# A change to a kernel

A Trainium2 kernel in raw Bass. Each change is traced through the code before it is run; then its result is given, and at the end why.

## The inputs

From the reference program:

~~~python
kernel_name = 'mk_adj_ffn_d2_adj_256_98c791'
~~~

The reference program's inputs, by name, type and shape:

~~~text
x: float32 [64, 256, 256]
adj: float32 [64, 256, 256]
nodemask: float32 [64, 256]
L0_gnn_W: float32 [256, 256]
L0_gnn_b: float32 [256]
L0_ffn_sW1: float32 [256, 256]
L0_ffn_sb1: float32 [256]
L0_ffn_sW2: float32 [256, 128]
L0_ffn_sb2: float32 [128]
L0_ffn_sW3: float32 [128, 256]
L0_ffn_sb3: float32 [256]
L0_ffn_eW1: float32 [4, 256, 128]
L0_ffn_eb1: float32 [4, 128]
L0_ffn_eW2: float32 [4, 128, 64]
L0_ffn_eb2: float32 [4, 64]
L0_ffn_eW3: float32 [4, 64, 256]
L0_ffn_eb3: float32 [4, 256]
L0_ffn_gW: float32 [256, 4]
L0_ffn_gb: float32 [4]
L1_gnn_W: float32 [256, 256]
L1_gnn_b: float32 [256]
L1_ffn_router_w: float32 [8, 256]
L1_ffn_w1: float32 [8, 256, 256]
L1_ffn_b1: float32 [8, 256]
L1_ffn_w2: float32 [8, 256, 256]
L1_ffn_b2: float32 [8, 256]
~~~

## The kernel

This version passes the check below. Parts that the changes do not touch are left out, as marked.

~~~python
from contextlib import ExitStack
import numpy as np
import concourse.bass as bass
from concourse import mybir
fp32 = mybir.dt.float32
f32r = mybir.dt.float32r
bf16 = mybir.dt.bfloat16
i32 = mybir.dt.int32
ALU = mybir.AluOpType
ACT = mybir.ActivationFunctionType
AX = mybir.AxisListType
P = 128
GRAPHS, N, D = 64, 256, 256
TOK = GRAPHS * N
T = 4
PT = T * P
PAIRS = GRAPHS // 2
RING = 4
KD = D // P
E0, E1 = 4, 8
# ... lines 21 to 23 left out
ROW = D + 5
CAP = TOK + P
NJ = TOK // P + E1
TILES = 2 * NJ
R = 2 * E1
# ... lines 29 to 34 left out
def constants():
# ... lines 36 to 48 left out
    c[:, C_CAP:C_CAP + R] = np.tile(CAP * np.arange(E1), 2)
# ... lines 50 to 62 left out
BANK, USE, HI_USE, USES, HI_USES = {}, {}, {}, [0] * 8, [0] * 8
for _j, _b in JOBS:
    USES[_b] += 1
    BANK[_j], USE[_j] = _b, USES[_b]
# ... lines 67 to 78 left out
LOW_ROW = 32
def build(nc, a, out):
    routed = [nc.dram_tensor(f"routed{r}", (E1 * CAP + E1 * P, ROW), fp32, kind="Internal").ap() for r in range(2)]
    bias_parts = nc.dram_tensor("bias_parts", (2, 2 * E1, D), fp32, kind="Internal").ap()
    ctx = ExitStack()
    with ctx:
        def sem(name):
            return ctx.enter_context(nc.semaphore(name))
        def keep(name, shape, dt=fp32, stack=ctx):
            return stack.enter_context(nc.sbuf_tensor(name, shape, dt))
# ... lines 89 to 100 left out
        gb = keep("gb", [P, E0])
        gWp = keep("gWp", [P, KD, 2 * E0], f32r)
# ... lines 103 to 113 stand in the diff
        btmp = keep("btmp", [P, B0_COLS], f32r, stage_stack)
        ostage = keep("ostage", [16, D], fp32, stage_stack)
# ... lines 116 to 121 left out
        stage_stack.close()
        A = ExitStack()
        def ka(name, shape, dt=fp32):
            return keep(name, shape, dt, A)
# ... lines 126 to 134 stand in the diff
        ATl = [ka(f"ATl_{s}", [P, 2, 2, N], f32r) for s in range(RING)]
        junk = ka("junk", [P, T, N], bf16)
# ... lines 137 to 144 stand in the diff
        ef = ka("ef", [P, 2, PT])
        cbT = ka("cbT", [P, PT], f32r)
        cb = ka("cb", [P, T, 16], f32r)
        st = {q: ka("st" + q, [P, T, 6]) for q in "0123"}
        mv = {q: ka("mv" + q, [P, T, 2]) for q in "0123"}
        vp = {q: ka("vp" + q, [P, 16]) for q in "0123"}
        rs = {q: ka("rs" + q, [P, 16]) for q in "0123"}
        deg, dz, nz = ka("deg", [P, T]), ka("dz", [P, T]), ka("nz", [P, T])
        dsc = [ka(f"dsc_{s}", [P, 3, T]) for s in range(RING)]
        ch = {n: ka("ch_" + n, [P, 2 * T, E1]) for n in ("lg", "key", "ex", "pr", "r1", "oh1", "r2", "oh2", "msk", "w", "c")}
        cs = {n: ka("cs_" + n, [P, 2 * T]) for n in ("m", "s", "rs", "a", "b", "m2", "s2", "rs2")}
# ... lines 156 to 162 stand in the diff
        tab_f = keep("tab_f", [P, 2 * TILES], fp32, C)
        packs_i = keep("packs_i", [P, TILES // PACK], i32, C)
        packs_f = keep("packs_f", [P, TILES // PACK], fp32, C)
        def kc(name, shape, dt=fp32):
            return keep(name, shape, dt, C)
        WC = 2 * KD * D
        b1r = kc("b1r", [P, 2 * E1 * D], f32r)
        U, UT, V2 = 8, 2, 2
        UNITS = TILES // UT
# ... lines 172 to 186 stand in the diff
        hf = [kc(f"hf_{v}", [P, UT * D]) for v in range(V2)]
# ... lines 188 to 194 stand in the diff
        hi_done = [sem(f"hi_done{b}") for b in range(8)]
        bank_free = [sem(f"bank_free{b}") for b in range(8)]
        w_loaded, w_hi, w_ready = sem("w_loaded"), sem("w_hi"), sem("w_ready")
        mb_kept = sem("mb_kept")
        bias_loaded, o_copied = sem("bias_loaded"), sem("o_copied")
        misc = sem("setup_steps")
        x_loaded, adj_loaded = [sem(f"x_loaded{s}") for s in range(RING)], [sem(f"adj_loaded{s}") for s in range(2)]
        deg_ready = sem("deg_ready")
        var_ready = {q: sem("var_ready" + q) for q in "0123"}
        rstd_ready = {q: sem("rstd_ready" + q) for q in "0123"}
        xn_ready = {q: sem("xn_ready" + q) for q in "0123"}
        nb_steps = sem("power_steps")
# ... lines 207 to 218 stand in the diff
        slot_used = sem("slot_used")
        g_loaded = [sem(f"g_loaded{u}") for u in range(U)]
        returned = [sem(f"returned{u}") for u in range(U)]
        rows_full, gT_hi, gT_lo = sem("rows_full"), sem("gT_hi"), sem("gT_lo")
# ... lines 223 to 229 stand in the diff
            turn, a_turn, first = n
            return first * per + k if a_turn == 0 else turn * (a_turn * per) + (first * per + k)
# ... lines 232 to 235 left out
        def rows_of(n, per, count):
            return bass.ds(val(n, per, 0), count)
        def w0(half, name, lo, cols):
# ... lines 239 to 242 left out
        def hold(eng):
            eng.sem_inc(held, 1)
        def loaded(engine, table, first, count, most):
            return nc.values_load_multi_w_load_instructions(table[0:1, bass.ds(first, count)], engines=(engine,), min_val=0, max_val=most)[1]
        STEPS = PAIRS + RING - 1
# ... lines 248 to 270 left out
        def over_units(eng, unit, second=lambda: None):
            with eng.Fori(0, MIXED) as j:
                for u in range(LONG):
                    unit(j, u, 0)
            for u in range(SPLIT_AT):
                unit(MIXED, u, 0)
            second()
            for u in range(SPLIT_AT, LONG):
                unit(MIXED, u, 1)
            with eng.Fori(MIXED + 1, LAST) as j:
                for u in range(LONG):
                    unit(j, u, 1)
            for u in range(UNITS - LAST * LONG):
                unit(LAST, u, 1)
        def unit_of(t, u, later=0):
            return t * LONG + (u + later)
        def in_turn(t, u, later):
            return t + (u + later) // LONG, (u + later) % LONG
        def comes(t, u, later):
            return not isinstance(t, int) or t * LONG + u + later < UNITS
# ... lines 291 to 293 left out
        def _(sp):
# ... lines 295 to 322 left out
            for r in range(2):
                for e in range(E1):
                    sp.dma_start(routed[r][E1 * CAP + e * P:E1 * CAP + (e + 1) * P, :], fillers).then_inc(padded, 16)
            sp.wait_ge(mb_steps, 1)
            for i, part in enumerate((mb_hi, mb_lo)):
                sp.dma_start(bias_parts[i], part[:, :].bitcast(fp32)).then_inc(mb_kept, 16)
            def load_experts():
                last, quarter = (None, 0, PAIRS - 1), E1 // 4
                sp.wait_ge(bank_free[BANK["M1g1"]], val(last, USES[BANK["M1g1"]], USE["M1g1"] + 1))
                for h in range(4):
                    experts = mstage[:, h * quarter * WC:(h + 1) * quarter * WC].rearrange("p (e w k n) -> p e w k n", e=quarter, w=2, k=KD)
                    for w, name in enumerate(("w1", "w2")):
                        for e in range(quarter):
                            sp.dma_start(experts[:, e, w, :, :], kp(a[name][h * quarter + e])).then_inc(mw_loaded[h], 16)
            def step(k):
# ... lines 338 to 340 left out
                if starts(k):
                    if k[1] != 0 or k[2] >= 1:
                        sp.wait_ge(bank_full[BANK["ATg1"]], val(ago(k, 1), USES[BANK["ATg1"]], USE["ATg1"]))
                        hold(sp)
                        sp.wait_ge(deg_ready, val(ago(k, 1), 1, 1))
                        hold(sp)
                    load_adj(nxt)
                if starts(k):
                    if active(d):
                        sp.wait_ge(xn_ready["3"], val(d, 1, 1))
                        hold(sp)
# ... lines 352 to 375 stand in the diff
        def _(act):
            def freed(job, n, ins):
                ins.then_inc(bank_free[BANK[job]], 1)
            def full(job, n):
                act.wait_ge(bank_full[BANK[job]], val(n, USES[BANK[job]], USE[job]))
            def high(job, n, dst, func=ACT.Copy):
                full(job, n)
                nc.scalar.activation(dst, ps[BANK[job]][:, :], func).then_inc(hi_done[BANK[job]], 1)
# ... lines 384 to 389 left out
            def expert_out(i, n):
                job = f"EP{i}"
                full(job, n)
                nc.scalar.activation(ef[:, i, :], ps[BANK[job]][:, :], ACT.Relu, bias=eb2[:, i:i + 1]).then_inc(bank_free[BANK[job]], 1)
            def conv_out(job, n, dst, gph, d):
# ... lines 395 to 398 left out
                ins.then_inc(bank_free[BANK[job]], 1)
# ... lines 400 to 404 left out
            def degrees(n):
                act.wait_ge(adj_loaded[slot(n, 2)], adj_value(n))
                for t in range(T):
                    ins = nc.scalar.activation(junk[:, t, :], adj[slot(n, 2)][:, t, :], ACT.Copy, accum_out=deg[:, t:t + 1])
# ... lines 409 to 414 left out
                    high(f"ATg{q}", n, ATh[slot(n)][:, q, :, :].rearrange("p a b -> p (a b)"))
            def router_in(n, i):
# ... lines 417 to 425 stand in the diff
                    lead_rows(a)
                    lead_adj(a)
# ... lines 428 to 430 left out
                if B:
                    for i in range(KD):
                        high(f"xT1k{i}", b, xThB[:, i, :])
# ... lines 434 to 441 left out
                if C_:
                    norm(c, "2", x[slot(c)], xnY)
# ... lines 444 to 452 stand in the diff
                if C_:
                    for i in range(KD):
                        high(f"xT2k{i}", c, xThY[:, i, :])
                if B:
                    for i in range(2):
                        high(f"E1e{i}", b, hh[:, 2 + i, :], ACT.Relu)
                    high("S2", b, s2h[:, :], ACT.Relu)
# ... lines 460 to 465 stand in the diff
                if B:
                    high("E1e2", b, hh[:, 0, :], ACT.Relu)
# ... lines 468 to 471 left out
                if B:
                    full("CBT", b)
                    nc.scalar.activation(cbT[0:16, :], ps[BANK["CBT"]][0:16, :], ACT.Copy).then_inc(bank_free[BANK["CBT"]], 1)
                if C_:
                    for q in range(2):
                        conv_out(f"M1g{q}", c, xnY, q, dsc[slot(c)][:, 2, :])
# ... lines 478 to 485 stand in the diff
                    norm(a, "1", x[slot(a)], xnB)
                if starts(k):
                    lead_adj(nxt)
                if C_:
                    act.wait_ge(scattered[slot(c, 2)], scatter_value(c))
                    norm(c, "3", x[slot(c)], pay[slot(c, 2)])
            rows = bass.ds(0, PT)
# ... lines 493 to 495 left out
            for row in (0, LOW_ROW):
                for name, src in (("g0", a["g0b"]), ("g1", a["g1b"]), ("sb1", a["sb1"]), ("eb1", a["eb1"]), ("sb2", a["sb2"])):
                    flat = src if len(src.shape) == 1 else src.rearrange("e n -> (e n)")
                    n = flat.shape[0]
                    act.dma_start(bstage[row:row + 1, B0[name]:B0[name] + n], flat.rearrange("(a n) -> a n", a=1)).then_inc(bias_loaded, 16)
# ... lines 501 to 507 left out
            for w, name in enumerate(("b1", "b2")):
# ... lines 509 to 511 left out
            for i in range(4):
                cols = slice(i * W0_COLS // 4, (i + 1) * W0_COLS // 4)
# ... lines 514 to 524 stand in the diff
                act.wait_ge(rows_full, n + 1)
                nc.scalar.activation(gTh[v][:, :], ps[v][:, :], ACT.Copy).then_inc(gT_hi, 1)
            def gelu(t, u, later):
# ... lines 528 to 535 stand in the diff
                n, v, q = unit_of(t, u), u % V2, u % U
                act.wait_ge(out_full, n + 1)
                for i in range(UT):
                    half = ps[6 + v][:, i * D:(i + 1) * D]
                    if r == 0:
                        ins = nc.scalar.activation(half, half, ACT.Identity, scale=g[q][:, i, D:D + 1], bias=g[q][:, i, D + 4:D + 5])
                    else:
                        if i == 0:
                            act.wait_ge(returned[q], slot_rows(t, u))
# ... lines 545 to 559 stand in the diff
            V = nc.vector
            def low(job, n, dst, hi, op=None):
                dve.wait_ge(hi_done[BANK[job]], val(n, HI_USES[BANK[job]], HI_USE[job]))
                bank = ps[BANK[job]]
                if op is None:
                    ins = V.tensor_tensor(dst, bank[:, :], hi, ALU.subtract)
                else:
                    ins = V.scalar_tensor_tensor(out=dst, in0=bank[:, :], scalar=0.0, in1=hi, op0=op, op1=ALU.subtract)
                ins.then_inc(bank_free[BANK[job]], 1)
            def low_scaled(job, n, dst, hi, gph, d):
# ... lines 570 to 574 left out
                ins.then_inc(bank_free[BANK[job]], 1)
# ... lines 576 to 594 left out
            def scales(n):
# ... lines 596 to 599 left out
                V.tensor_tensor(dsc[s][:, 2, :], rs["0"][:, 8:12], mask_cols[:, rows_of(n, T, T)], ALU.mult).then_inc(scale_ready, 1)
            CHOICE_STEPS = 37
            def choices(b, d, B, D_):
# ... lines 603 to 611 left out
                if B:
                    job = "GL"
                    dve.wait_ge(bank_full[BANK[job]], val(b, USES[BANK[job]], USE[job]))
# ... lines 615 to 617 left out
                    V.tensor_tensor(ch["lg"][:, 0:T, 0:E0], ch["lg"][:, 0:T, 0:E0], gates[:, :, E0:2 * E0], ALU.add).then_inc(bank_free[BANK[job]], 1)
                    dve.wait_ge(bank_free[BANK[job]], val(b, USES[BANK[job]], USE[job] + 1))
                else:
                    V.sem_inc(choice_steps, 1)
                    k[0] += 1
                if D_:
                    job = "RL"
                    dve.wait_ge(bank_full[BANK[job]], val(d, USES[BANK[job]], USE[job]))
                    V.tensor_copy(ch["lg"][:, T:2 * T, :], ps[BANK[job]][:, 0:T * E1].rearrange("p (t e) -> p t e", t=T))\
                        .then_inc(bank_free[BANK[job]], 1)
                    dve.wait_ge(bank_free[BANK[job]], val(d, USES[BANK[job]], USE[job] + 1))
# ... lines 629 to 662 left out
                if D_:
                    V.tensor_copy(mb[:, :, 0:E1], ch["oh1"][:, T:2 * T, :])
                    V.tensor_copy(mb[:, :, E1:R], ch["oh2"][:, T:2 * T, :]).then_inc(mask_ready, 1)
# ... lines 666 to 684 left out
                if B:
# ... lines 686 to 689 left out
                    V.tensor_tensor(cb[:, :, 8:12], ch["c"][:, 0:T, 0:E0], cb[:, :, 0:4].bitcast(fp32), ALU.subtract).then_inc(cb_ready, 1)
                else:
                    V.sem_inc(choice_steps, 2)
                    k[0] += 2
                yield
                if D_:
# ... lines 696 to 707 left out
                    dve.wait_ge(bank_full[BANK[job]], val(d, USES[BANK[job]], USE[job]))
# ... lines 709 to 713 left out
                    V.tensor_tensor(base[:, :], ps[BANK[job]][:, T * R:(T + 1) * R], base[:, :], ALU.add).then_inc(bank_free[BANK[job]], 1)
# ... lines 715 to 721 left out
                    V.tensor_copy(idx[s][:, :, :], idx_f[:, :, :]).then_inc(idx_ready, 1)
                else:
                    V.sem_inc(choice_steps, 14)
# ... lines 725 to 728 left out
                    low(f"xT0k{i}", n, xTlA[:, i, :], xThA[:, i, :].bitcast(fp32))
            def lead_adj(n):
# ... lines 731 to 739 stand in the diff
                    lead_rows(a)
                    lead_adj(a)
                if A:
                    low_scaled("T0g0", a, TlA, ThA, 0, dsc[slot(a)][:, 0, :])
                if B:
                    for i in range(KD):
                        low(f"xT1k{i}", b, xTlB[:, i, :], xThB[:, i, :].bitcast(fp32))
# ... lines 747 to 787 left out
                if B:
                    for i in range(2):
# ... lines 790 to 799 stand in the diff
                    dve.wait_ge(x3_ready, val(c, 2, 2))
                    stats(c, "3", x[slot(c)])
                if starts(k):
                    lead_adj(nxt)
                if B:
                    for q in range(2):
                        job = f"O1g{q}"
                        dve.wait_ge(bank_full[BANK[job]], val(b, USES[BANK[job]], USE[job]))
                        half = x[slot(b)][:, 2 * q:2 * q + 2, :].rearrange("p a b -> p (a b)")
                        V.tensor_tensor(half, half, ps[BANK[job]][:, :], ALU.add).then_inc(bank_free[BANK[job]], 1)
                    for q in range(2):
                        dve.wait_ge(bank_free[BANK[f"O1g{q}"]], val(b, USES[BANK[f"O1g{q}"]], USE[f"O1g{q}"] + 1))
# ... lines 812 to 822 left out
            V.memset(otmp[:, :], 1.0).then_inc(dve_setup, 1)
            dve.wait_ge(dve_setup, 1)
            V.memset(cb[:, :, 12:14].bitcast(fp32), 1.0)
            V.memset(ones_r[:, :].bitcast(fp32), 1.0).then_inc(dve_setup, 1)
            dve.wait_ge(dve_setup, 2)
# ... lines 828 to 834 left out
            V.tensor_copy(mask_cols[:, :], ps[0][:, 0:P]).then_inc(dve_setup, 1)
            dve.wait_ge(dve_setup, 3)
            for b in range(8):
                V.sem_inc(bank_free[b], 1)
# ... lines 839 to 844 left out
            V.tensor_copy(brow[:, :], bstage[:, :]).then_inc(dve_setup, 1)
            V.tensor_copy(ohi[:, :], ostage[:, :])
            V.tensor_copy(mb_hi[:, :], mb_stage[:, :]).then_inc(dve_setup, 1)
            dve.wait_ge(dve_setup, 5)
            V.tensor_tensor(mb_lo[:, :], mb_stage[:, :], mb_hi[:, :].bitcast(fp32), ALU.subtract).then_inc(mb_steps, 1)
            V.tensor_copy(btmp[LOW_ROW:LOW_ROW + 1, :], brow[LOW_ROW:LOW_ROW + 1, :].bitcast(fp32)).then_inc(dve_setup, 1)
            V.tensor_tensor(olo[:, :], ostage[:, :], ohi[:, :].bitcast(fp32), ALU.subtract).then_inc(dve_setup, 1)
            dve.wait_ge(dve_setup, 7)
            V.tensor_tensor(brow[LOW_ROW:LOW_ROW + 1, :], bstage[LOW_ROW:LOW_ROW + 1, :], btmp[LOW_ROW:LOW_ROW + 1, :].bitcast(fp32), ALU.subtract)
            V.tensor_scalar(otmp[:, :], ohi[:, :].bitcast(fp32), cst[0:16, C_MH:C_MH + 1], None, ALU.mult)
            V.memset(o_bias[:, :].bitcast(fp32), 0.0).then_inc(dve_setup, 1)
            dve.wait_ge(dve_setup, 8)
            V.scalar_tensor_tensor(out=o_bias[0:16, :], in0=olo[:, :].bitcast(fp32), scalar=cst[0:16, C_ML:C_ML + 1], in1=otmp[:, :],
                                   op0=ALU.mult, op1=ALU.add)
            for i in range(4):
                dve.wait_ge(w_hi, i + 1)
                cols = slice(i * W0_COLS // 4, (i + 1) * W0_COLS // 4)
                V.tensor_tensor(w0l[:, cols], stage[:, cols], w0h[:, cols].bitcast(fp32), ALU.subtract).then_inc(w_ready, 1)
# ... lines 863 to 867 left out
            dve.wait_ge(idx_ready, PAIRS)
            k = [0]
            def b_step(ins):
                k[0] += 1
                ins.then_inc(b_steps, 1)
                dve.wait_ge(b_steps, k[0])
            V.tensor_copy(cnt_i[:, 0:R], base[:, :]).then_inc(counts_ready, 1)
# ... lines 875 to 877 left out
            b_step(V.tensor_copy(cnt_i[:, R:2 * R], cnt_f[:, 0:R]))
            b_step(V.tensor_scalar(cnt_i[:, 2 * R:3 * R], cnt_i[:, R:2 * R], 7, None, ALU.logical_shift_right))
            b_step(V.tensor_copy(cnt_f[:, R:2 * R], cnt_i[:, 2 * R:3 * R]))
            b_step(V.tensor_scalar(cnt_f[:, R:2 * R], cnt_f[:, R:2 * R], float(P), None, ALU.mult))
            b_step(V.tensor_copy(cnt_f[:, 2 * R:3 * R], cnt_f[:, R:2 * R]))
            rows_to = cnt_f[:, 2 * R:3 * R].rearrange("p (r e) -> p r e", r=2)
            for e in range(1, E1):
                b_step(V.tensor_tensor(rows_to[:, :, e:e + 1], rows_to[:, :, e:e + 1], rows_to[:, :, e - 1:e], ALU.add))
# ... lines 886 to 892 stand in the diff
                firsts, experts = (tab_f[:, h * TILES + r * NJ:h * TILES + (r + 1) * NJ] for h in range(2))
                b_step(V.reduce_sum(firsts, jumps[:, :, :], axis=AX.X))
                b_step(V.reduce_sum(experts, ends_before[:, :, 0:E1 - 1], axis=AX.X))
                b_step(V.tensor_tensor(firsts, firsts, cst[:, C_J:C_J + NJ], ALU.add))
                eight = lambda ap: ap.rearrange("p (j i) -> p j i", i=PACK)
                mine = slice(r * NJ // PACK, (r + 1) * NJ // PACK)
                b_step(V.tensor_tensor(eight(experts), eight(experts), cst[:, C_POW:C_POW + PACK].unsqueeze(1).to_broadcast([P, NJ // PACK, PACK]), ALU.mult))
                b_step(V.reduce_sum(packs_f[:, mine], eight(experts), axis=AX.X))
# ... lines 901 to 918 stand in the diff
                n = unit_of(t, u)
                q = u % U
                dve.wait_ge(returned[q], slot_rows(t, u))
                V.tensor_copy(isel[q][:, :, 0:1], g[q][:, :, D + 2:D + 3]).then_inc(sel_ready, 1)
                if r == 0:
                    dve.wait_ge(y_scaled, n + 1)
                    for i in range(UT):
                        ins = V.scalar_tensor_tensor(out=ysb[q][:, i, :], in0=g[q][:, i, 0:D], scalar=g[q][:, i, D + 3:D + 4],
                                                     in1=ps[6 + u % V2][:, i * D:(i + 1) * D], op0=ALU.mult, op1=ALU.add)
                    ins.then_inc(y_ready, 1)
                dve.wait_ge(y_ready, n + (V2 + 1))
# ... lines 930 to 942 stand in the diff
            G = nc.gpsimd
            for s in range(2):
                pool.dma_start(idx_credit[:, 2 * s:2 * s + 2], a["consts"][:, 0:2]).then_inc(scattered[s], 2 * T * 16)
            for u in range(U):
                pool.dma_start(idx_credit[:, 4 + 2 * u:6 + 2 * u], a["consts"][:, 0:2]).then_inc(returned[u], UT * 16)
            pool.wait_ge(dve_setup, 3)
            def power(n, q, cols):
                per = 2 if q == "0" else 1
                pool.wait_ge(var_ready[q], val(n, per, per))
                G.tensor_tensor(rs[q][:, 0:cols], vp[q][:, 0:cols], minus_half[:, 0:cols], ALU.pow).then_inc(pow_ready[q], 1)
                pool.wait_ge(pow_ready[q], val(n, 1, 1))
                G.tensor_tensor(rs[q][:, 12:16], vp[q][:, 12:16], rs[q][:, 0:T], ALU.mult).then_inc(rstd_ready[q], 1)
            def residual(n, name, add, ready):
                for q in range(2):
                    job = f"{name}g{q}"
                    pool.wait_ge(bank_free[BANK[job]], val(n, USES[BANK[job]], USE[job] + 1))
                    half = lambda b: b[:, 2 * q:2 * q + 2, :].rearrange("p a b -> p (a b)")
                    G.tensor_tensor(half(x[slot(n)]), half(x[slot(n)]), half(add), ALU.add).then_inc(ready, 1)
            def send(n):
# ... lines 962 to 967 stand in the diff
                                             in_=pay[s][:, t, :], in_offset=None).then_inc(scattered[s], 16)
            def step(k):
                a, b, c, d, e, nxt = k, ago(k, 1), ago(k, 2), ago(k, 3), ago(k, 4), ago(k, -1)
                A, B, C_, D_ = active(a), active(b), active(c), active(d)
# ... lines 972 to 982 left out
                    power(a, "1", T)
                if C_:
# ... lines 985 to 992 stand in the diff
                hold(pool)
                pool.wait_ge(sel_ready, unit_of(t, u) + 1)
                hold(pool)
                q = u % U
                for i in range(UT):
                    at = bass.IndirectOffsetOnAxis(ap=isel[q][:, i, 0:1], axis=0)
                    if r == 0:
                        G.indirect_dma_start(out=out, out_offset=at, in_=ysb[q][:, i, :], in_offset=None,
                                             bounds_check=TOK - 1, oob_is_err=False).then_inc(returned[q], 16)
                    else:
                        G.indirect_dma_start(out=out, out_offset=at, in_=ysb[q][:, i, :], in_offset=None,
# ... lines 1004 to 1010 left out
        def _(pe):
            mm, turn = nc.tensor.matmul, nc.tensor.transpose
            ident = cst[:, C_ID:C_ID + P]
            def free(job, n):
                pe.wait_ge(bank_free[BANK[job]], val(n, USES[BANK[job]], USE[job]))
            def read_out(job, n):
                pe.wait_ge(bank_free[BANK[job]], val(n, USES[BANK[job]], USE[job] + 1))
# ... lines 1018 to 1032 left out
            def linear(n, name, xt, h, l, w, bias, graphs=range(2)):
                if 0 in graphs:
                    read_out(f"{xt}k1", n)
                for q in graphs:
                    job = f"{name}g{q}"
                    free(job, n)
                    for i in range(2):
# ... lines 1040 to 1042 left out
                        for k in range(KD):
                            cols = slice(t * P, (t + 1) * P)
                            ins = mm3(o, (h[:, k, cols], l[:, k, cols]), W(w, k * D, D), False, k == KD - 1)
                    filled(job, ins)
            def conv(n, s, name, h, l, loops, graphs=range(2)):
                for q in graphs:
                    job = f"{name}g{q}"
                    free(job, n)
                    for i in range(2):
                        o = ps[BANK[job]][:, i * D:(i + 1) * D]
                        for jb in range(2):
                            cols = slice(i * P, (i + 1) * P)
# ... lines 1055 to 1088 left out
            def step(k):
                a, b, c, d, nxt = k, ago(k, 1), ago(k, 2), ago(k, 3), ago(k, -1)
                A, B, C_, D_ = active(a), active(b), active(c), active(d)
# ... lines 1092 to 1106 left out
                if B:
# ... lines 1108 to 1111 left out
                    for t in range(T):
                        o = ps[BANK[job]][:, t * 2 * E0:(t + 1) * 2 * E0]
                        for i in range(KD):
                            cols = slice(t * P, (t + 1) * P)
# ... lines 1116 to 1143 left out
                if D_:
                    job = "POS"
                    pe.wait_ge(mask_ready, val(d, 1, 1))
# ... lines 1147 to 1176 left out
                if B:
                    for i in range(2):
                        if i == 1 and starts(k):
                            lead_adj(nxt)
                        parts = [(q, ps[BANK[f"O1g{q}"]][:, i * D:(i + 1) * D], slice((2 * q + i) * P, (2 * q + i + 1) * P)) for q in range(2)]
                        for q, o, cols in parts:
                            if i == 0:
                                free(f"O1g{q}", b)
                            mm(o, cbT[:, cols], o_bias[:, :], start=True, stop=False)
# ... lines 1186 to 1192 stand in the diff
                                    filled(f"O1g{q}", ins)
            pe.wait_ge(misc, 16)
            pe.wait_ge(mask_loaded, 16)
            turn(ps[0][:, 0:P], mask_rows[:, :], ident).then_inc(mask_turned, 1)
            pe.wait_ge(w_ready, 7)
            over_steps(pe, step)
            pe.wait_ge(table_ready, 1)
# ... lines 1200 to 1211 left out
            def product(bank, w, h, l, experts, full, between=None):
                kept = None
                for i, e in enumerate(experts):
# ... lines 1215 to 1218 left out
                    for k in range(KD):
                        cols = slice((i * KD + k) * P, (i * KD + k + 1) * P)
# ... lines 1221 to 1228 left out
            def first_product(t, u, later, experts):
                v = (u + later) % V2
                pe.wait_ge(gT_lo, unit_of(t, u, later) + 1)
                product(2 + v, 0, gTh[v], gTl[v], experts, hid_full)
            def hidden_turned(t, u):
                v = u % V2
                pe.wait_ge(hf_ready, unit_of(t, u) + 1)
                turned(4 + v, lambda i, k: hf[v][:, (i * KD + k) * P:(i * KD + k + 1) * P], hidT_full)
            def second_product(t, u, experts, between=None):
                v = u % V2
                pe.wait_ge(hT_lo, unit_of(t, u) + 1)
                pe.wait_ge(y_ready, unit_of(t, u) + 1)
# ... lines 1241 to 1259 left out
            pe.wait_ge(mw_ready, 4)
# ... lines 1261 to 1287 left out
~~~

## The check

Each version is built for the chip and then run in the instruction-level simulator with its race detector on. The run must end, and the outputs must be finite and agree with the reference within bounds. A version can fail by a data race, a semaphore race, a deadlock, NaN or inf, wrong values, a read of memory that it has not written, or a refusal by the build. The simulator fills memory that was never written with NaN and refuses most reads of bytes that still belong to an earlier tile.

## Change 1, to the kernel above

~~~diff
--- before.py
+++ after.py
@@ -103,11 +103,14 @@
         base = keep("base", [P, R])
         tok = keep("tok", [P, T])
         minus_half = keep("minus_half", [P, 16])
+        warm = keep("warm", [P, 1])
         mask_rows = keep("mask_rows", [P, P])
         mask_cols = keep("mask_cols", [P, P])
         idx_credit = keep("idx_credit", [P, 4 + 16])
         cnt_i = keep("cnt_i", [P, 3 * R], i32)
         cnt_f = keep("cnt_f", [P, 4 * R])
+        pay = [keep(f"pay_{s}", [P, T, ROW]) for s in range(2)]
+        idx = [keep(f"idx_{s}", [P, 2, T], i32) for s in range(2)]
         stage_stack = ExitStack()
         stage = keep("stage", [P, W0_COLS], fp32, stage_stack)
         bstage = keep("bstage", [P, B0_COLS], fp32, stage_stack)
@@ -126,9 +129,9 @@
         xnY = ka("xnY", [P, T, D])
         xThY, xTlY = ka("xThY", [P, KD, PT], f32r), ka("xTlY", [P, KD, PT], f32r)
         ThY, TlY = ka("ThY", [P, T, D], f32r), ka("TlY", [P, T, D], f32r)
-        xT3 = ka("xT3", [P, KD, PT])
-        ka("staged_biases", [P, T, D])
-        pay = [ka(f"pay_{s}", [P, T, ROW]) for s in range(2)]
+        xnB = ka("xnB", [P, T, D])
+        xThB, xTlB = ka("xThB", [P, KD, PT], f32r), ka("xTlB", [P, KD, PT], f32r)
+        xT3, mixed = ka("xT3", [P, KD, PT]), ka("mixed", [P, T, D])
         x = [ka(f"x_{s}", [P, T, D]) for s in range(RING)]
         adj = [ka(f"adj_{s}", [P, T, N]) for s in range(2)]
         ATh = [ka(f"ATh_{s}", [P, 2, 2, N], f32r) for s in range(RING)]
@@ -137,8 +140,6 @@
         xnA = ka("xnA", [P, T, D])
         xThA, xTlA = ka("xThA", [P, KD, PT], f32r), ka("xTlA", [P, KD, PT], f32r)
         ThA, TlA = ka("ThA", [P, T, D], f32r), ka("TlA", [P, T, D], f32r)
-        xnB = ka("xnB", [P, T, D])
-        xThB, xTlB = ka("xThB", [P, KD, PT], f32r), ka("xTlB", [P, KD, PT], f32r)
         hh, hl = ka("hh", [P, 4, PT], f32r), ka("hl", [P, 4, PT], f32r)
         gh, gl = hh[:, 2:4, :], hl[:, 2:4, :]
         s2h, s2l = ka("s2h", [P, PT], f32r), ka("s2l", [P, PT], f32r)
@@ -156,7 +157,6 @@
         rt = {n: ka("rt_" + n, [P, T, c]) for n, c in (("pos", R), ("q1", E1), ("q2", E1))}
         mb = ka("mb", [P, T, R], bf16)
         idx_f = ka("idx_f", [P, 2, T])
-        idx = [ka(f"idx_{s}", [P, 2, T], i32) for s in range(2)]
         A.close()
         C = ExitStack()
         tab_i = keep("tab_i", [P, 2 * TILES], i32, C)
@@ -172,15 +172,6 @@
         LONG = 2 * U
         HALF_UNIT = NJ // UT
         isel = [kc(f"isel_{u}", [P, UT, 2], i32) for u in range(U)]
-        S = ExitStack()
-        keep("leaving", [P, 8 * E1 * P], fp32, S)
-        mstage = keep("mstage", [P, E1 * WC], fp32, S)
-        w1h = keep("w1h", [P, E1 * WC], f32r, S)
-        B = ExitStack()
-        scratch = [[keep(n, [P, NJ, E1], fp32, B) for n in ("ends_before_0", "jumps_0")]]
-        B.close()
-        w1l = keep("w1l", [P, E1 * WC], f32r, S)
-        S.close()
         g = [kc(f"g_{u}", [P, UT, ROW]) for u in range(U)]
         gTh = [kc(f"gTh_{v}", [P, UT * D], f32r) for v in range(V2)]
         gTl = [kc(f"gTl_{v}", [P, UT * D], f32r) for v in range(V2)]
@@ -188,7 +179,10 @@
         hTh = [kc(f"hTh_{v}", [P, UT * D], f32r) for v in range(V2)]
         hTl = [kc(f"hTl_{v}", [P, UT * D], f32r) for v in range(V2)]
         ysb = [kc(f"ysb_{u}", [P, UT, D]) for u in range(U)]
-        scratch.append([kc(n, [P, NJ, E1]) for n in ("ends_before_1", "jumps_1")])
+        w1l = kc("w1l", [P, E1 * WC], f32r)
+        mstage = w1l[:, :].bitcast(fp32)
+        w1h = kc("w1h", [P, E1 * WC], f32r)
+        scratch = [kc(n, [P, NJ, E1]) for n in ("ends_before", "jumps")]
         C.close()
         ps = [ctx.enter_context(nc.psum_tensor(f"bank{b}", [P, 512], fp32)) for b in range(8)]
         bank_full = [sem(f"bank_full{b}") for b in range(8)]
@@ -207,12 +201,13 @@
         scale_ready = sem("scale_ready")
         x1_ready, x3_ready = sem("x1_ready"), sem("x3_ready")
         shift_ready, exp_ready, diff_ready, exp2_ready, cb_ready = (sem(s) for s in ("shift_ready", "exp_ready", "diff_ready", "exp2_ready", "cb_ready"))
-        gh_ready, gl_ready = sem("gh_ready"), sem("gl_ready")
+        gated, gh_ready = sem("gated"), sem("gh_ready")
         mask_ready, idx_ready = sem("mask_ready"), sem("idx_ready")
         choice_steps, dz_ready = sem("choice_steps"), sem("dz_ready")
         pow_ready = {q: sem("pow_ready" + q) for q in "0123"}
         st_ready, mv_ready = {q: sem("st_ready" + q) for q in "0123"}, {q: sem("mv_ready" + q) for q in "0123"}
         scattered = [sem(f"scattered{s}") for s in range(2)]
+        last_scattered = [sem(f"last_scattered{r}") for r in range(2)]
         counts_ready, padded, table_ready = sem("counts_ready"), sem("padded"), sem("table_ready")
         m_loaded, mw_hi, mw_ready = sem("m_loaded"), sem("mw_hi"), sem("mw_ready")
         mw_loaded = [sem(f"mw_loaded{h}") for h in range(4)]
@@ -223,7 +218,8 @@
         hid_full, hf_ready = sem("hid_full"), sem("hf_ready")
         hidT_full, hT_hi, hT_lo = sem("hidT_full"), sem("hT_hi"), sem("hT_lo")
         out_full, y_scaled, y_ready, sel_ready = sem("out_full"), sem("y_scaled"), sem("y_ready"), sem("sel_ready")
-        dve_setup, act_steps, a_done, m_clear, b_steps, mb_steps = (sem(n) for n in ("dve_setup", "act_steps", "a_done", "m_clear", "b_steps", "mb_steps"))
+        dve_setup, act_steps, a_done, b_steps, mb_steps = (sem(n) for n in ("dve_setup", "act_steps", "a_done", "b_steps", "mb_steps"))
+        b1_clear = sem("b1_clear")
         mask_turned, mask_loaded, held = sem("mask_turned"), sem("mask_loaded"), sem("held")
         block = ctx.enter_context(nc.Block())
         def val(n, per, k):
@@ -352,24 +348,31 @@
                     load(nxt)
             over_steps(sp, step)
             sp.wait_ge(counts_ready, 1)
-            for r in range(2):
+            def fill_up(r):
                 for row in loaded(mybir.EngineType.SP, cnt_i, r * E1, E1, E1 * CAP):
                     sp.dma_start(routed[r][bass.ds(row, P), :], fillers).then_inc(padded, 16)
-            for s in range(2):
-                sp.wait_ge(scattered[s], (PAIRS // 2 + 1) * 2 * T * 16)
+            fill_up(0)
+            sp.wait_ge(scattered[0], (PAIRS // 2 + 1) * 2 * T * 16)
+            sp.wait_ge(scattered[1], PAIRS // 2 * 2 * T * 16)
+            sp.wait_ge(last_scattered[0], T * 16)
             sp.sem_inc(a_done, 1)
-            sp.wait_ge(m_clear, 1)
             sp.wait_ge(mb_kept, 2 * 16)
-            for i, row in enumerate((0, LOW_ROW)):
+            sp.wait_ge(b1_clear, 1)
+            for i, row in enumerate((0, 1)):
                 sp.dma_start(b1r[row:row + 1, :].bitcast(fp32), bias_parts[i].rearrange("(a e) n -> a (e n)", a=1)).then_inc(m_loaded, 16)
-            sp.wait_ge(padded, 2 * R * 16)
+            sp.wait_ge(padded, (R + E1) * 16)
             def load_unit(t, u, r):
                 sp.wait_ge(slot_used, t * LONG + (u + 1))
                 hold(sp)
                 for i, row in enumerate(loaded(mybir.EngineType.SP, tab_i, t * (LONG * UT) + u * UT, UT, E1 * CAP + (E1 - 1) * P)):
                     sp.dma_start(g[u % U][:, i, :], routed[r][bass.ds(row, P), :]).then_inc(g_loaded[u % U], 16)
+            def second_rank():
+                fill_up(1)
+                sp.wait_ge(padded, 2 * R * 16)
+                sp.wait_ge(last_scattered[1], T * 16)
+                sp.wait_ge(table_ready, 2)
             sp.wait_ge(table_ready, 1)
-            over_units(sp, load_unit, lambda: sp.wait_ge(table_ready, 2))
+            over_units(sp, load_unit, second_rank)
             for u in range(U):
                 sp.wait_ge(returned[u], (UNITS // U + 1) * UT * 16)
         @block.scalar
@@ -417,9 +420,15 @@
                 job = f"xT3k{i}"
                 full(job, n)
                 nc.scalar.activation(xT3[:, i, :], ps[BANK[job]][:, :], ACT.Copy).then_inc(bank_free[BANK[job]], 1)
+            def weights_high(h):
+                quarter = E1 // 4
+                act.wait_ge(mw_loaded[h], 16 * 2 * quarter)
+                cols = slice(h * quarter * WC, (h + 1) * quarter * WC)
+                nc.scalar.activation(w1h[:, cols], mstage[:, cols], ACT.Copy).then_inc(mw_hi, 1)
             def step(k):
                 a, b, c, d, nxt = k, ago(k, 1), ago(k, 2), ago(k, 3), ago(k, -1)
                 A, B, C_, D_ = active(a), active(b), active(c), active(d)
+                last = k[1] == 0 and k[2] == STEPS - 1
                 if k[1] == 0 and k[2] == 0:
                     act.wait_ge(x_loaded[0], 16)
                     norm(a, "0", x[0], xnA)
@@ -444,9 +453,14 @@
                 if B:
                     for m in range(2):
                         high(f"S1m{m}", b, hh[:, m, :], ACT.Relu)
+                if last:
+                    weights_high(0)
+                    weights_high(1)
                 if B or D_:
                     act.wait_ge(shift_ready, val(b, 1, 1))
                     nc.scalar.activation(ch["ex"][:, :, :], ch["key"][:, :, :], ACT.Exp).then_inc(exp_ready, 1)
+                if last:
+                    weights_high(2)
                 if A:
                     for q in range(2):
                         conv_out(f"M0g{q}", a, xnA, q, dsc[slot(a)][:, 0, :])
@@ -460,6 +474,9 @@
                 if B or D_:
                     act.wait_ge(diff_ready, val(b, 1, 1))
                     nc.scalar.activation(ch["pr"][:, 0:T, :], ch["w"][:, 0:T, :], ACT.Exp).then_inc(exp2_ready, 1)
+                if last:
+                    weights_high(3)
+                    nc.scalar.activation(warm[:, :], minus_half[:, 0:1], ACT.Gelu)
                 if C_:
                     for q in range(2):
                         high_scaled(f"T1g{q}", c, ThY, q, dsc[slot(c)][:, 1, :])
@@ -478,8 +495,8 @@
                 if B:
                     expert_out(1, b)
                     for i in range(2):
-                        act.wait_ge(bank_free[BANK[f"G{i}"]], val(b, USES[BANK[f"G{i}"]], USE[f"G{i}"] + 1))
-                        nc.scalar.activation(gh[:, i, :], ef[:, i, :], ACT.Copy).then_inc(gh_ready, 1)
+                        act.wait_ge(gated, val(b, 2, i + 1))
+                        nc.scalar.activation(gh[:, i, :], ps[BANK[f"G{i}"]][:, :], ACT.Copy).then_inc(gh_ready, 1)
                 if starts(k):
                     lead_rows(nxt)
                 if A:
@@ -514,11 +531,6 @@
                 nc.scalar.activation(w0h[:, cols], stage[:, cols], ACT.Copy).then_inc(w_hi, 1)
             act.wait_ge(mb_kept, 2 * 16)
             over_steps(act, step)
-            quarter = E1 // 4
-            for h in range(4):
-                act.wait_ge(mw_loaded[h], 16 * 2 * quarter)
-                cols = slice(h * quarter * WC, (h + 1) * quarter * WC)
-                nc.scalar.activation(w1h[:, cols], mstage[:, cols], ACT.Copy).then_inc(mw_hi, 1)
             act.sem_inc(y_ready, V2)
             def rows_high(t, u, later):
                 n, v = unit_of(t, u, later), (u + later) % V2
@@ -528,8 +540,8 @@
                 n, v = unit_of(t, u, later), (u + later) % V2
                 act.wait_ge(hid_full, n + 1)
                 nc.scalar.activation(hf[v][:, :], ps[2 + v][:, :], ACT.Gelu).then_inc(hf_ready, 1)
-            def hidden_high(t, u):
-                n, v = unit_of(t, u), u % V2
+            def hidden_high(t, u, later):
+                n, v = unit_of(t, u, later), (u + later) % V2
                 act.wait_ge(hidT_full, n + 1)
                 nc.scalar.activation(hTh[v][:, :], ps[4 + v][:, :], ACT.Copy).then_inc(hT_hi, 1)
             def weighted(t, u, r):
@@ -545,15 +557,17 @@
                         ins = nc.scalar.activation(ysb[q][:, i, :], half, ACT.Copy, scale=g[q][:, i, D + 1:D + 2])
                 ins.then_inc(y_scaled if r == 0 else y_ready, 1)
             def unit(t, u, r):
-                hidden_high(t, u)
                 if comes(t, u, 1):
                     gelu(t, u, 1)
                 if comes(t, u, 2):
                     rows_high(t, u, 2)
+                if comes(t, u, 1):
+                    hidden_high(t, u, 1)
                 weighted(t, u, r)
             rows_high(0, 0, 0)
             rows_high(0, 0, 1)
             gelu(0, 0, 0)
+            hidden_high(0, 0, 0)
             over_units(act, unit)
         @block.vector
         def _(dve):
@@ -731,9 +745,17 @@
                 flat = lambda t, q: t[slot(n)][:, q, :, :].rearrange("p a b -> p (a b)")
                 for q in range(2):
                     low(f"ATg{q}", n, flat(ATl, q), flat(ATh, q).bitcast(fp32))
+            def weights_low(h):
+                quarter = E1 * WC // 4
+                dve.wait_ge(mw_hi, h + 1)
+                cols = slice(h * quarter, (h + 1) * quarter)
+                V.tensor_tensor(w1l[:, cols], mstage[:, cols], w1h[:, cols].bitcast(fp32), ALU.subtract).then_inc(mw_ready, 1)
             def step(k):
                 a, b, c, d, nxt = k, ago(k, 1), ago(k, 2), ago(k, 3), ago(k, -1)
                 A, B, C_, D_ = active(a), active(b), active(c), active(d)
+                if k[1] == 0 and k[2] == STEPS - 1:
+                    V.memset(b1r[:, :].bitcast(fp32), 0.0).then_inc(b1_clear, 1)
+                    weights_low(0)
                 chain = choices(b, d, B, D_) if B or D_ else iter(())
                 go = lambda: next(chain, None)
                 if k[1] == 0 and k[2] == 0:
@@ -790,10 +812,11 @@
                         job = f"G{i}"
                         dve.wait_ge(bank_full[BANK[job]], val(b, USES[BANK[job]], USE[job]))
                         dve.wait_ge(bank_free[BANK[f"EP{i}"]], val(b, USES[BANK[f"EP{i}"]], USE[f"EP{i}"] + 1))
-                        V.tensor_tensor(ef[:, i, :], ef[:, i, :], ps[BANK[job]][:, :], ALU.mult).then_inc(bank_free[BANK[job]], 1)
+                        V.tensor_tensor(ps[BANK[job]][:, :], ps[BANK[job]][:, :], ef[:, i, :], ALU.mult).then_inc(gated, 1)
                     for i in range(2):
+                        job = f"G{i}"
                         dve.wait_ge(gh_ready, val(b, 2, i + 1))
-                        V.tensor_tensor(gl[:, i, :], ef[:, i, :], gh[:, i, :].bitcast(fp32), ALU.subtract).then_inc(gl_ready, 1)
+                        V.tensor_tensor(gl[:, i, :], ps[BANK[job]][:, :], gh[:, i, :].bitcast(fp32), ALU.subtract).then_inc(bank_free[BANK[job]], 1)
                 if starts(k):
                     lead_rows(nxt)
                 if C_:
@@ -886,7 +909,7 @@
             b_step(V.tensor_scalar(cnt_f[:, 3 * R:4 * R], cnt_f[:, R:2 * R], -1.0, float(CAP), ALU.mult, ALU.add))
             jump = cnt_f[:, 3 * R:4 * R].rearrange("p (r e) -> p r e", r=2)
             def make_table(r):
-                ends_before, jumps = scratch[r]
+                ends_before, jumps = scratch
                 b_step(V.tensor_tensor(ends_before[:, :, :], cst[:, C_J:C_J + NJ].unsqueeze(2).to_broadcast([P, NJ, E1]),
                                        rows_to[:, r, :].unsqueeze(1).to_broadcast([P, NJ, E1]), ALU.is_ge))
                 b_step(V.tensor_tensor(jumps[:, :, :], ends_before[:, :, :], jump[:, r, :].unsqueeze(1).to_broadcast([P, NJ, E1]), ALU.mult))
@@ -901,18 +924,15 @@
                 V.tensor_copy(packs_i[:, mine], packs_f[:, mine])
                 V.tensor_copy(tab_i[:, r * NJ:(r + 1) * NJ], firsts).then_inc(table_ready, 1)
             make_table(0)
-            quarter = E1 * WC // 4
-            for h in range(4):
-                dve.wait_ge(mw_hi, h + 1)
-                cols = slice(h * quarter, (h + 1) * quarter)
-                V.tensor_tensor(w1l[:, cols], mstage[:, cols], w1h[:, cols].bitcast(fp32), ALU.subtract).then_inc(mw_ready, 1)
+            for h in range(1, 4):
+                weights_low(h)
             V.sem_inc(slot_used, U)
             def rows_low(t, u, later):
                 n, v = unit_of(t, u, later), (u + later) % V2
                 dve.wait_ge(gT_hi, n + 1)
                 V.tensor_tensor(gTl[v][:, :], ps[v][:, :], gTh[v][:, :].bitcast(fp32), ALU.subtract).then_inc(gT_lo, 1)
-            def hidden_low(t, u):
-                n, v = unit_of(t, u), u % V2
+            def hidden_low(t, u, later):
+                n, v = unit_of(t, u, later), (u + later) % V2
                 dve.wait_ge(hT_hi, n + 1)
                 V.tensor_tensor(hTl[v][:, :], ps[4 + v][:, :], hTh[v][:, :].bitcast(fp32), ALU.subtract).then_inc(hT_lo, 1)
             def finish(t, u, r):
@@ -930,13 +950,15 @@
                 dve.wait_ge(sel_ready, n + 1)
                 V.sem_inc(slot_used, 1)
             def unit(t, u, r):
-                hidden_low(t, u)
                 if comes(t, u, 2):
                     rows_low(t, u, 2)
+                if comes(t, u, 1):
+                    hidden_low(t, u, 1)
                 finish(t, u, r)
             rows_low(0, 0, 0)
             rows_low(0, 0, 1)
             make_table(1)
+            hidden_low(0, 0, 0)
             over_units(dve, unit)
         @block.gpsimd
         def _(pool):
@@ -962,6 +984,12 @@
                 pool.wait_ge(idx_ready, val(n, 1, 1))
                 hold(pool)
                 s = slot(n, 2)
+                if n[1] == 0 and n[2] == PAIRS - 1:
+                    for i in range(2):
+                        for t in range(T):
+                            G.indirect_dma_start(out=routed[i], out_offset=bass.IndirectOffsetOnAxis(ap=idx[s][:, i, t:t + 1], axis=0),
+                                                 in_=pay[s][:, t, :], in_offset=None).then_inc(last_scattered[i], 16)
+                    return
                 for t in range(T):
                     for i in range(2):
                         G.indirect_dma_start(out=routed[i], out_offset=bass.IndirectOffsetOnAxis(ap=idx[s][:, i, t:t + 1], axis=0),
@@ -985,8 +1013,6 @@
                     residual(c, "M1", xnY, x3_ready)
                     power(c, "3", T)
             over_steps(pool, step)
-            pool.wait_ge(mask_ready, PAIRS)
-            G.memset(b1r[:, :].bitcast(fp32), 0.0).then_inc(m_clear, 1)
             send((None, 0, PAIRS - 1))
             def send_back(t, u, r):
                 pool.wait_ge(y_ready, unit_of(t, u) + (V2 + 1))
@@ -1186,7 +1212,7 @@
                             mm3(o, (s2h[:, cols], s2l[:, cols]), W("sW3", 0, D), False, False)
                         for e in range(2):
                             if i == 0:
-                                pe.wait_ge(gl_ready, val(b, 2, e + 1))
+                                read_out(f"G{e}", b)
                             for q, o, cols in parts:
                                 ins = mm3(o, (gh[:, e, cols], gl[:, e, cols]), W("eW3", e * D, D), False, e == 1)
                                 if e == 1 and i == 1:
~~~

### Trace

1. Hunks in order.
- Persistent area: `warm`, `pay` and `idx` move in or are added.
- Region A: `xnB`, `xThB`, `xTlB` move before `xT3`; `mixed` replaces `staged_biases`.
- Region C: the S and B stacks go; `w1l`, `mstage` (a view of `w1l`), `w1h` and one shared `scratch` pair follow `ysb`.
- Semaphores: `gl_ready`, `m_clear` out; `gated`, `last_scattered`, `b1_clear` in.
- SP: padding fill split by rank, bias rows 0 and 1, `second_rank`.
- ACT: weight conversion inside the last step, a Gelu on `warm`, `gh` read from PSUM, `hidden_high` one unit ahead.
- DVE: `b1r` memset and `weights_low(0)` in the last step, product kept in PSUM, `hidden_low` ahead, shared scratch.
- Pool: the last pair's send split by rank, memset removed.
- PE: `read_out(f"G{e}")`.

2. Space. `pay` is 2·4·261·4 = 8352 B, `idx` 64 B, `warm` 4 B: the persistent part grows 8420 B. A loses 8416 B. New A is 36 buffers' worth of 4096 B-class tensors up to `cbT` (147456 B) plus 5264 B of small ones, 152720 B. C: tables 4624, `b1r` to 21008, `isel` to 21136, `g` to 37840, `gTh`/`gTl` to 46032, `hf` to 50128, `hTh`/`hTl` to 58320, `ysb` to 74704, `w1l` to 107472, `w1h` to 140240, scratch to 148944. C stays under A, so the peak grows by about 4 B plus any padding.

3. Does the early `b1r` memset hit live data? It covers 4624–21008: `xThY`, `xTlY`, `ThY`, `TlY` (4096–20480) and the first 528 B of `xnB`. STEPS = 35; at step 34 a, b, c are 34, 33, 32, inactive, and d = 31. The last use of these is pair 31 at step 33. DVE there ran `dve.wait_ge(x3_ready, val(c, 2, 2))`, and `residual` increments that after `bank_free` of M1g1, which follows PE's last M1 matmul. Reads of `xThY` and `ThY` are therefore complete. Closed.

4. Does the weight load hit live data? `mstage` is 74704–107472: `ATh`, `ATl`, `junk`, `xnA`, `xThA`, part of `xTlA`. SP waits for M1g1 of pair 31 to be read out, after the last conv read `ATh`/`ATl`; the A-stage buffers ended with pair 31 at step 31. `w1h` is 107472–140240: rest of `xTlA`, `ThA`, `TlA`, `hh`, `hl`, `s2h`, part of `s2l`, last read by PE at step 32, before M1 of step 33. The Trainium skill's TensorE page says matmuls start and complete in program order, so M1's completion covers them. `ef`, `cb` and `ch` begin above 140240.

5. Scratch, 140240–148944, reaches `ef`, `cbT`, `cb`, statistics and `dsc`. `make_table(0)` runs after `idx_ready` reaches PAIRS, hence after the router read `pay` of pair 31, hence after norm "3". The second table reuses scratch on the same engine, and each reader ends in `b_step`, which waits. Closed.

6. In-place `w1l`: `weights_low(h)` waits `mw_hi >= h+1`, so ACT has read that quarter. DVE reads `mstage[:, cols]` and writes the identical addresses, equal strides, two-source op. Quarters are 2·WC = 2048 columns on both sides. `mw_hi` and `mw_ready` reach 4.

7. Can step 34 lock? ACT waits `mw_loaded[0]` and `[1]`, then `shift_ready`; DVE waits `mw_hi >= 1`, then runs the choices. The load's own wait is met at step 33. The call of `load_experts` is left out; its definition just ahead of SP's `step`, with no call among the printed lines after the loop, points into `step`. DVE waits for quarter 0 only, which ACT makes before it needs DVE. Quarters 2 and 3 need DMA only. No cycle in the printed lines.

8. Setup aliasing: `xnB` now lies at 20480, possibly under staging. Its first writer is ACT's norm "1" of pair 0, which needs M0 from PE, and PE waits `w_ready >= 7` first. ACT also waits `mb_kept`. `x` starts at 40960, later than the former 37024, so early loads move away from staging. `mixed` has no printed access.

9. Gating. DVE writes `ps = ps * ef`: one PSUM and one SBUF input, fp32 output, legal by the PSUM page. ACT waits `gated` 2b+i+1, reads, increments `gh_ready`; DVE waits that before the subtraction and frees once. PE's `read_out` waits USE+1, the value `gl` reaches. Accesses to one bank by ACT and DVE are thus serial. Does holding G0 longer deadlock? DVE waits for G1 full and EP1 read before freeing G0; that fails if G1 reuses G0's bank. JOBS is left out, so this stays an unseen condition.

10. Scatter counts. Pair 31 uses slot 1. `scattered[1]` gets a credit of 128 and 15 pairs: 16·128 = `PAIRS // 2 * 2 * T * 16`. `scattered[0]` gets 17·128. Each `last_scattered` gets 4·16 = 64. `pay` and `idx` do not alias C, so C may start while this send runs. Rank 1 loads wait `last_scattered[1]` in `second_rank`. Padding: initial 16 DMAs plus 8 give (R+E1)·16; the other 8 are issued only afterwards, then 2·R·16. `cnt_i[:, 0:R]` is not rewritten in the printed lines.

11. Bias rows: DVE clears all partitions, SP waits `b1_clear`, then writes rows 0 and 1. Clearing everything suits a contraction that sums rows; its operand slice is left out, but any slice from 0 spanning row 32 contains row 1.

12. Reordered units. Unit 0 follows `hidden_high(0)` with gelu(1), rows_high(2), hidden_high(1), weighted(0). For middle u, hidden_high(u+1) needs hidden_turned(u+1), possibly behind second_product(u), which needs `y_ready >= u+1`: 2 initial plus units 0..u−2, all done. `hidden_low(u+1)` precedes finish(u), and its input comes before weighted(u). `hTh[(u+1)%2]` was read by product u−1, covered by `out_full >= u` in weighted(u−1). `hf[(u+1)%2]` was read by hidden_turned(u−1), covered by earlier hidden_high. gTh for u+2 is covered by gelu(u+1) having seen `hid_full`. The last unit skips through `comes`. No lock or overwrite appears for any PE order that fits the previous code.

13. `warm` is only written; its input `minus_half` is already used by Pool. The Gelu changes no value; the table load goes with the function.

14. Weighing: every printed alias and count closes. The riskiest new access is the `b1r` memset over `ThY`/`TlY`, closed by `dve.wait_ge(x3_ready, val(c, 2, 2))`. The residual risk is the unseen bank map for G0 and G1, a possible deadlock. The forecast is a pass.

Verdict before the run: it passes the check (chance of passing: 78 in 100).

### Result

The version failed with a semaphore race.

~~~text
SemaphoreRace: Activation (I-4189) increments semaphore 218:y_ready from 70 to 71 and is not ordered after Pool (I-9188)'s wait for it >= 70, which can be met by DVE (I-7909) (incremented it to 70) and also by this update: on hardware the wait may pass after either.
~~~

## Trying a fix

NJ = 136 and UT = 2 make `HALF_UNIT` 68. ACT's 2 initial counts plus DVE's `finish` of units 0 to 67 bring `y_ready` to 70, the value Pool awaits before sending unit 67 back. ACT's `weighted` of unit 68, the first with r = 1, makes it 71. It waits `out_full >= 69`; that product needs `hT_lo >= 69` and only `y_ready >= 69`. Before the change, DVE ran `hidden_low` of unit 68 after `finish` of unit 67; `if comes(t, u, 1): hidden_low(t, u, 1)` moved it ahead, removing the order. One repair is to put ACT's first rank 1 increment after DVE's last. The `second` callback likely stands exactly there, as on SP, so one constant wait suffices. Later ACT increments follow in its queue; `y_scaled` has one incrementer.

~~~diff
--- before.py
+++ after.py
@@ -569,5 +569,5 @@
             gelu(0, 0, 0)
             hidden_high(0, 0, 0)
-            over_units(act, unit)
+            over_units(act, unit, lambda: act.wait_ge(y_ready, HALF_UNIT + V2))
         @block.vector
         def _(dve):
~~~

ACT now waits for 70 before unit 68, so its step to 71 comes after DVE's increment to 70 and cannot be what meets Pool's wait. DVE reaches that value using ACT's `weighted(67)`, `rows_high(69)` and `hidden_high(68)`, all queued before the new wait, so no cycle appears. No buffer or count changes. What remains is a later fault that this stop concealed, or a left-out split point other than unit 68. Chance of passing: 88 in 100.

The patched version passed the check.

The run confirms that ordering ACT's first rank 1 increment after DVE's last rank 0 one cures the fault; the patched version was not run on a chip. ACT's increment would also be safe if it were ordered after Pool's wait, which puts it after DVE's last increment as well. That `second` runs between units 67 and 68 was a guess at the left-out `SPLIT_AT`, which the pass bears out. The wait also holds back `gelu(69)`, `rows_high(70)` and `hidden_high(69)`, an overlap given up once. A place in `weighted`, just before the rank 1 copy, would spare them.

## Why change 1 failed

The deciding rule is that of a wait for at least a count: an increment it did not count but that could also meet it must be ordered after the wait, or after the increments it did count. Before the change the second held: the rank 1 product needed a `hidden_low` that DVE ran behind `finish` of the last rank 0 unit, which itself waits on `y_ready`.

By the code a chip could be harmed too. Pool's other wait, `sel_ready >= 68`, covers only `isel`, so the send could read `ysb[3]` before DVE writes it. This was not run, and it depends on timing.

The trace in hindsight. Step 12 failed. It took "middle u", counted "2 initial plus units 0..u−2, all done" correctly, and concluded "No lock or overwrite appears". It treated each `y_ready` value as having one source and never took unit 68, where the source changes from DVE to ACT. The printed `ins.then_inc(y_scaled if r == 0 else y_ready, 1)` and DVE's `ins.then_inc(y_ready, 1)` show that change.

PE's wait for a unit is one increment short of Pool's wait for the unit before it: `unit_of(t, u) + 1` against `unit_of(t, u) + (V2 + 1)`. That increment is the one left uncovered.

Step 14's "every printed alias and count closes" fell with it, and its ranking of the `b1r` memset as the riskiest access looked at memory only. Step 4 also misplaced a boundary, without harm here. By the printed sizes `xThA` lies at 104448 to 108544, so `mstage`, which ends at 107472, stops inside `xThA`, and `w1h` covers the rest of `xThA` and all of `xTlA`.

The bank-map deadlock left open in step 9 is no fault: the patched version keeps those G0/G1 lines unchanged and passes.

To carry over. When a change software-pipelines a stage ahead of the step that ends the previous unit, list every engine that increments each shared semaphore. At the unit where the incrementing engine changes, check that the new engine's first increment is still ordered after the old engine's last, or else after every wait that the old engine's increments are to meet.
